# A change to a kernel

A Trainium2 kernel in raw Bass. Each change is traced through the code before it is run; then its result is given, and at the end why.

## The inputs

From the reference program:

~~~python
kernel_name = 'mk_adj_resnorm_d2_adj_r2_402dfb'
_drawn_inputs = setup_inputs
def setup_inputs(seed: int=0):
    np.random.seed(seed)
    _w = jnp.asarray
    def _rec_inputs():
        import jax
        import jax.numpy as jnp
        _gk = jax.random.key(seed)
        x = -0.0005207 + 1.001 * jax.random.normal(jax.random.fold_in(_gk, 1), (8192, 128), jnp.float32)
        _a = jax.random.bernoulli(jax.random.fold_in(_gk, 2), 0.000976562, (8192, 8192))
        _a = jnp.logical_or(_a, jnp.swapaxes(_a, -1, -2))
        _a = jnp.logical_or(_a, jnp.eye(8192, dtype=bool))
        _af = _a.astype(jnp.float32)
        _af = _af * jax.random.uniform(jax.random.fold_in(_gk, 3), (8192, 8192), jnp.float32, 0.05, 1)
        adj = _af
        return (x, adj)
    x, adj = _rec_inputs()
    def _L0_gnn_setup():
        import jax, jax.numpy as jnp
        import numpy as np
        N = 8192
        F_IN = 128
        F_OUT = 128
        key = jax.random.key(seed)
        k1, k2, k3, k4 = jax.random.split(key, 4)
        x = jax.random.normal(k1, (N, F_IN), dtype=jnp.float32)
        adj = jax.random.uniform(k2, (N, N), dtype=jnp.float32)
        bound = 1.0 / np.sqrt(2 * F_IN)
        W = jax.random.uniform(k3, (F_OUT, 2 * F_IN), minval=-bound, maxval=bound, dtype=jnp.float32)
        b = jax.random.uniform(k4, (F_OUT,), minval=-bound, maxval=bound, dtype=jnp.float32)
        return {'x': x, 'adj': adj, 'W': W, 'b': b}
    _L0_gnn_all = _L0_gnn_setup()
    _L0_gnn_in = {k: v for k, v in _L0_gnn_all.items() if k in ('W', 'b')}
    del _L0_gnn_all
    def _L1_gnn_setup():
        import jax, jax.numpy as jnp
        import numpy as np
        N = 4096
        IN_DIM = 128
        OUT_DIM = 128
        EDGE_P = 0.002
        key = jax.random.key(seed)
        k1, k2, k3, k4 = jax.random.split(key, 4)
        H = jax.random.normal(k1, (N, IN_DIM), dtype=jnp.float32)
        A = (jax.random.uniform(k2, (N, N)) < EDGE_P).astype(jnp.float32)
        limit = np.sqrt(6.0 / (IN_DIM + OUT_DIM)).astype(np.float32)
        W = jax.random.uniform(k3, (OUT_DIM, IN_DIM), minval=-limit, maxval=limit, dtype=jnp.float32)
        bound = 1.0 / np.sqrt(IN_DIM)
        b = jax.random.uniform(k4, (OUT_DIM,), minval=-bound, maxval=bound, dtype=jnp.float32)
        return {'H': H, 'A': A, 'W': W, 'b': b}
    _L1_gnn_all = _L1_gnn_setup()
    _L1_gnn_in = {k: v for k, v in _L1_gnn_all.items() if k in ('W', 'b')}
    del _L1_gnn_all
    return {'x': x, 'adj': adj, 'L0_gnn_W': _L0_gnn_in['W'], 'L0_gnn_b': _L0_gnn_in['b'], 'L1_gnn_W': _L1_gnn_in['W'], 'L1_gnn_b': _L1_gnn_in['b']}
def setup_inputs(seed=0):
    import zlib
    import numpy as np
    out = dict(_drawn_inputs(seed))
    spreads = {}
    factors = {}
    for name, (base, spread) in spreads.items():
        noise = np.random.default_rng([zlib.crc32(name.encode()), seed]).standard_normal(out[name].shape)
        drawn = base * np.exp(spread * noise) if base else spread * noise
        out[name] = jnp.asarray(drawn.astype(out[name].dtype))
    for name, factor in factors.items():
        out[name] = (out[name] * factor).astype(out[name].dtype)
    return out
~~~

## The kernel

This version passes the check below.

~~~python
import concourse.bass as bass
from concourse import mybir
from contextlib import ExitStack
P = 128
F = 128
MB = 512
KC = MB // P
NB = 16
SB = 4
TILE = KC * MB
RAW = 4
STAGED = 4
AHEAD = 3
LAST = F - 1
EPS = 1e-5
TINY = 1.2e-38
def row_steps(row):
    s, r = divmod(row, SB)
    fresh = [("F", row, j) for j in range(SB * s, NB)]
    double = [("D", row, j) for j in range(SB * s)]
    late = [("L", SB * u + r, SB * (s - 1) + v) for u in range(s) for v in range(SB)]
    mixed = fresh[:8]
    for n, step in enumerate(double):
        mixed += [step, late[n]] + fresh[8 + n:9 + n]
    return mixed + fresh[8 + len(double):]
def last_steps():
    c = NB - SB
    head = [(0, c), (0, c + 1), (0, c + 2), (1, c), (1, c + 1), (1, c + 2), (2, c), (0, c + 3), (2, c + 1),
            (1, c + 3), (2, c + 2), (2, c + 3)]
    return [("X", *at) for at in head + [(i, j) for i in range(3, NB) for j in range(c, NB)]]
STEPS = [step for row in range(NB) for step in row_steps(row)] + last_steps()
COUNT = len(STEPS)
END0 = [max(t for t, (kind, i, _) in enumerate(STEPS) if i == row and kind in "FD") for row in range(NB)]
OWN = {row: max(t for t, (kind, i, _) in enumerate(STEPS) if i == row and kind == "D") for row in range(SB, NB)}
END1 = [max(t for t, (kind, i, _) in enumerate(STEPS) if i == row and kind == "X") for row in range(NB)]
LATE = [t for t, (kind, _, _) in enumerate(STEPS) if kind == "L"]
GROUPS = [LATE[n:n + SB] for n in range(0, len(LATE), SB)]
SCALE = [7] * (NB - 1) + [6]
DIAGONAL = [t for t, (kind, i, j) in enumerate(STEPS) if kind in "LX" and i == j]
def two_layers(nc, tiles, x_t, w0_t, w1_t, b0, b1, eye, out):
    fp32, fp32r = mybir.dt.float32, mybir.dt.float32r
    ALU, ACT = mybir.AluOpType, mybir.ActivationFunctionType
    x1_spill = nc.dram_tensor("x1_spill", (NB, P, MB), fp32, kind="Internal").ap()
    low_spill = nc.dram_tensor("low_spill", (NB, P, MB), fp32, kind="Internal").ap()
    out_v = out.rearrange("(i c p) f -> i p c f", c=KC, p=P)
    def ended0(t):
        return [row for row in range(NB) if END0[row] == t]
    def scaled(t):
        return [row for row in range(NB) if END0[row] + SCALE[row] == t]
    def owned(t):
        return [row for row in OWN if OWN[row] == t]
    def ended1(t):
        return [row for row in range(NB) if END1[row] == t]
    def grouped(t):
        return [n for n in range(len(GROUPS)) if GROUPS[n][-1] == t]
    ctx = ExitStack()
    with ctx:
        def sb(name, shape, dt=fp32):
            return ctx.enter_context(nc.sbuf_tensor(name, shape, dt))
        def pb(name):
            return ctx.enter_context(nc.psum_tensor(name, [P, MB], fp32))
        def sem(name):
            return ctx.enter_context(nc.semaphore(name))
        def chunked(t):
            return t.rearrange("p (c f) -> p c f", c=KC)
        z_hi = sb("z_hi", [P, NB, KC, F], fp32r)
        z_lo = sb("z_lo", [P, NB, KC, F], fp32r)
        g_hi = sb("g_hi", [P, NB, KC, F], fp32r)
        g_lo = sb("g_lo", [P, NB, KC, F], fp32r)
        a_hi = sb("a_hi", [P, 2, KC, MB], fp32r)
        a_lo = sb("a_lo", [P, 2, KC, MB], fp32r)
        raw = sb("raw", [P, RAW * TILE + MB])
        acc_t = sb("acc_t", [P, MB])
        wide = sb("wide", [P, MB])
        h = sb("h", [P, MB])
        x1 = sb("x1", [P, MB])
        low_own = sb("low_own", [P, MB])
        low_late = raw[:, RAW * TILE:RAW * TILE + MB]
        wn_t = sb("wn_t", [P, F])
        ws_t = sb("ws_t", [P, F])
        w1c = sb("w1c", [P, F])
        ident = sb("ident", [P, P])
        not_last = sb("not_last", [P, 1])
        b0_col = sb("b0_col", [P, 1])
        b0_last = sb("b0_last", [P, 1])
        eps = sb("eps", [P, KC])
        minus_one = sb("minus_one", [P, KC])
        minus_half = sb("minus_half", [P, 2 * KC])
        stats = sb("stats", [P, KC, 6])
        mean_var = sb("mean_var", [P, KC, 2])
        deg_pos = sb("deg_pos", [P, KC])
        pow_in = sb("pow_in", [P, 2 * KC])
        pow_out = sb("pow_out", [P, 2 * KC])
        g_scale = sb("g_scale", [P, KC])
        dinv = sb("dinv", [P, NB * KC])
        mean_var2 = sb("mean_var2", [P, 3, KC, 2])
        pow_in2 = sb("pow_in2", [P, KC])
        rstd2 = sb("rstd2", [P, 3, KC])
        shift2 = sb("shift2", [P, 3, KC])
        h_v, x1_v, g_raw = chunked(h[:, :]), chunked(x1[:, :]), chunked(wide[:, :])
        averager, w1_raw, b1_row = (low_own[:, n * F:(n + 1) * F] for n in range(3))
        staged = [h[:, :], x1[:, :], low_own[:, :], low_late]
        x1_back = z_hi[:, :, :, :].bitcast(fp32)
        low_back = z_lo[:, :, :, :].bitcast(fp32).rearrange("p j c f -> p j (c f)")
        sum_t = [acc_t, wide]
        relu_v = chunked(low_late)
        h2 = [chunked(t[:, :]) for t in (h, x1, low_own)]
        acc0, acc1, own, ps_tr, late0, late1 = (pb(n) for n in ("acc0", "acc1", "own", "ps_tr", "late0", "late1"))
        acc = [acc0, acc1]
        late = [late0, late1]
        ps_z = [chunked(t[:, :]) for t in (late0, late1, ps_tr, own)]
        last_sum = [acc0, own, acc1]
        ps_out = [chunked(t[:, :]) for t in late]
        tr_v = chunked(ps_tr[:, :])
        s_wnld, s_wn = sem("wn_loaded"), sem("wn_shifted")
        s_const, s_fill = sem("const_loaded"), sem("constants_filled")
        s_w, s_w1fill, s_w1ld, s_mean, s_w1 = (sem(n) for n in ("ws_ready", "w1_room_filled", "w1_loaded",
                                                                "w1_mean_in_psum", "w1_centred"))
        s_xs = [sem(f"x_staged{n}") for n in range(STAGED)]
        s_zp, s_zh, s_z = sem("z_in_psum"), sem("z_hi_ready"), sem("z_ready")
        s_raw = [sem(f"raw_loaded{n}") for n in range(RAW)]
        s_diag = sem("one_added")
        s_hi, s_lo = sem("a_hi_ready"), sem("a_lo_ready")
        s_hifree, s_lofree = sem("a_hi_multiplied"), sem("a_lo_multiplied")
        s_xt, s_row, s_oa = sem("x_t_loaded"), sem("layer0_row_done"), sem("acc_t_ready")
        s_tr, s_h, s_stat = sem("h_in_psum"), sem("h_ready"), sem("stats_ready")
        s_rstd, s_gr, s_gh, s_g = sem("powers_ready"), sem("g_raw_ready"), sem("g_hi_ready"), sem("g_ready")
        s_x1, s_x1st = sem("x1_ready"), sem("x1_stored")
        s_own, s_ownst = sem("own_low_copied"), sem("own_low_stored")
        s_sum, s_latest = sem("late_low_copied"), sem("late_low_stored")
        s_x1back, s_x1last = sem("x1_back"), sem("last_x1_moved")
        s_lowback, s_lowlast = sem("low_back"), sem("last_low_back")
        s_lowfull = [sem(f"full_low{u}_back") for u in range(NB // SB - 1)]
        s_acc, s_pj, s_relu = sem("row_sum_ready"), sem("row_projected"), sem("relu_ready")
        s_res, s_stat2, s_rstd2 = sem("residual_added"), sem("last_stats_ready"), sem("last_powers_ready")
        s_y = sem("y_ready")
        s_yst = [sem(f"y_stored{n}") for n in range(3)]
        s_ylast = sem("last_y_stored")
        s_dve, s_pool = sem("dve_step"), sem("pool_step")
        block = ctx.enter_context(nc.Block())
        @block.sync
        def _(sp):
            def load_x(j):
                if j >= STAGED:
                    sp.wait_ge(s_zp, j - STAGED + 1)
                sp.dma_start(staged[j % STAGED], x_t[:, j * MB:(j + 1) * MB]).then_inc(s_xs[j % STAGED], 16)
            sp.dma_start(wn_t[:, :], w0_t[F:2 * F, :]).then_inc(s_wnld, 16)
            load_x(0)
            for t, (_, row, col) in enumerate(STEPS):
                if t >= RAW:
                    sp.wait_ge(s_lo, t - RAW + 1)
                n = t % RAW
                sp.dma_start(raw[:, n * TILE:(n + 1) * TILE], tiles[row * NB + col, :, :]).then_inc(s_raw[n], 16)
                if t == 0:
                    load_x(1)
                    load_x(2)
                elif t + 2 < NB:
                    load_x(t + 2)
            sp.wait_ge(s_y, NB)
            n = (NB - 1) % 3
            sp.dma_start(out_v[NB - 1, :, :, :], h2[n]).then_inc(s_ylast, 16)
            for n in range(3):
                sp.wait_ge(s_yst[n], 16 * len(range(n, NB - 1, 3)))
            sp.wait_ge(s_ylast, 16)
        @block.scalar
        def _(act):
            def round_z(j):
                act.wait_ge(s_zp, j + 1)
                nc.scalar.activation(z_hi[:, j, :, 0:LAST], ps_z[j % len(ps_z)][:, :, 0:LAST], ACT.Copy
                                     ).then_inc(s_zh, 1)
            def round_tile(t):
                n = t % RAW
                act.wait_ge(s_raw[n], 16 * (t // RAW + 1))
                if t in DIAGONAL:
                    act.wait_ge(s_diag, DIAGONAL.index(t) + 1)
                if t >= 2:
                    act.wait_ge(s_hifree, t - 1)
                    act.wait_ge(s_lo, t - 1)
                nc.scalar.activation(a_hi[:, t % 2, :, :],
                                     raw[:, n * TILE:(n + 1) * TILE].rearrange("p (c m) -> p c m", c=KC),
                                     ACT.Copy).then_inc(s_hi, 1)
            def copy_row(row):
                act.wait_ge(s_row, row + 1)
                nc.scalar.activation(acc_t[:, :], acc[row % 2][:, :], ACT.Identity, bias=b0_col[:, 0:1]
                                     ).then_inc(s_oa, 1)
            def copy_own(row):
                act.wait_ge(s_lofree, OWN[row] + 1)
                if row == SB:
                    act.wait_ge(s_w1, 1)
                else:
                    act.wait_ge(s_ownst, 16 * (row - SB))
                nc.scalar.activation(low_own[:, :], own[:, :], ACT.Copy).then_inc(s_own, 1)
            def fetch_h(row):
                act.wait_ge(s_tr, row + 1)
                if row > 0:
                    act.wait_ge(s_x1, row)
                nc.scalar.activation(h_v[:, :, 0:LAST], tr_v[:, :, 0:LAST], ACT.Copy).then_inc(s_h, 1)
            def round_g(row):
                act.wait_ge(s_gr, row + 1)
                nc.scalar.activation(g_hi[:, row, :, :], g_raw, ACT.Copy).then_inc(s_gh, 1)
            def relu(row):
                act.wait_ge(s_pj, row + 1)
                if row == 0:
                    act.wait_ge(s_latest, 16 * len(GROUPS))
                else:
                    act.wait_ge(s_res, row)
                for c in range(KC):
                    k = row * KC + c
                    done = nc.scalar.activation(relu_v[:, c, :], ps_out[row % 2][:, c, :], ACT.Relu,
                                                scale=dinv[:, k:k + 1])
                done.then_inc(s_relu, 1)
            def finish(row):
                act.wait_ge(s_rstd2, row + 1)
                n = row % 3
                for c in range(KC):
                    done = nc.scalar.activation(h2[n][:, c, :], h2[n][:, c, :], ACT.Identity,
                                                bias=shift2[:, n, c:c + 1], scale=rstd2[:, n, c:c + 1])
                done.then_inc(s_y, 1)
            for j in range(AHEAD):
                round_z(j)
            for t in range(COUNT + 9):
                if t < COUNT:
                    round_tile(t)
                if 2 <= t and t + 1 < NB:
                    round_z(t + 1)
                for row in ended0(t - 2):
                    copy_row(row)
                for row in owned(t - 2):
                    copy_own(row)
                for row in ended0(t - 3):
                    fetch_h(row)
                for row in ended1(t - 3):
                    relu(row)
                for row in scaled(t - 1):
                    round_g(row)
                for row in ended1(t - 8):
                    finish(row)
        @block.vector
        def _(dve):
            def step_done(op, n):
                op.then_inc(s_dve, 1)
                dve.wait_ge(s_dve, n)
            dve.wait_ge(s_wnld, 16)
            nc.vector.tensor_scalar(wn_t[:, 0:LAST], wn_t[:, 0:LAST], wn_t[:, LAST:F], None, ALU.subtract
                                    ).then_inc(s_wn, 1)
            nc.vector.memset(z_hi[:, :, :, LAST:F].bitcast(fp32), 1.0)
            nc.vector.memset(z_lo[:, :, :, LAST:F].bitcast(fp32), 0.0)
            nc.vector.memset(eps[:, :], EPS)
            nc.vector.memset(minus_one[:, :], -1.0)
            nc.vector.memset(minus_half[:, :], -0.5).then_inc(s_fill, 1)
            def rest_of_z(j):
                dve.wait_ge(s_zh, j + 1)
                nc.vector.tensor_tensor(z_lo[:, j, :, 0:LAST], ps_z[j % len(ps_z)][:, :, 0:LAST],
                                        z_hi[:, j, :, 0:LAST].bitcast(fp32), ALU.subtract).then_inc(s_z, 1)
            def prepare_self():
                dve.wait_ge(s_const, 4 * 16)
                nc.vector.tensor_scalar(ws_t[:, 0:LAST], ws_t[:, 0:LAST], ws_t[:, LAST:F], None, ALU.subtract)
                nc.vector.tensor_scalar(not_last[:, :], ident[:, LAST:P], -1.0, 1.0, ALU.mult, ALU.add)
                step_done(nc.vector.tensor_scalar(b0_col[:, :], b0_col[:, :], b0_last[:, 0:1], None, ALU.subtract), 1)
                nc.vector.tensor_tensor(b0_col[:, :], b0_col[:, :], ident[:, LAST:P], ALU.add)
                step_done(nc.vector.memset(ws_t[:, LAST:F], 0.0), 2)
                step_done(nc.vector.tensor_tensor(ws_t[:, 0:LAST], ws_t[:, 0:LAST], ident[:, 0:LAST], ALU.add), 3)
                nc.vector.tensor_scalar(ws_t[:, 0:LAST], ws_t[:, 0:LAST], ident[:, LAST:P], None, ALU.subtract
                                        ).then_inc(s_w, 1)
            def room_for_w1():
                nc.vector.memset(h_v[:, :, LAST:F], 0.0)
                nc.vector.memset(averager, 1.0 / F)
                nc.vector.memset(b1_row, 0.0).then_inc(s_w1fill, 1)
            START = 4
            def centre_w1():
                dve.wait_ge(s_mean, 1)
                step_done(nc.vector.tensor_tensor(w1c[:, :], w1_raw, own[:, 0:F], ALU.subtract), START + 1)
                nc.vector.scalar_tensor_tensor(w1c[:, :], w1c[:, :], not_last[:, 0:1], b1_row, ALU.mult, ALU.add
                                               ).then_inc(s_w1, 1)
            def add_one(t):
                n = t % RAW
                dve.wait_ge(s_raw[n], 16 * (t // RAW + 1))
                across = raw[:, n * TILE:n * TILE + KC * (MB + P)].rearrange("p (c m) -> p c m", c=KC)[:, :, 0:P]
                nc.vector.tensor_tensor(across, across, ident[:, :].unsqueeze(1).to_broadcast([P, KC, P]), ALU.add
                                        ).then_inc(s_diag, 1)
            def rest_of_tile(t):
                dve.wait_ge(s_hi, t + 1)
                if t >= 2:
                    dve.wait_ge(s_lofree, t - 1)
                n = t % RAW
                nc.vector.tensor_tensor(a_lo[:, t % 2, :, :],
                                        raw[:, n * TILE:(n + 1) * TILE].rearrange("p (c m) -> p c m", c=KC),
                                        a_hi[:, t % 2, :, :].bitcast(fp32), ALU.subtract).then_inc(s_lo, 1)
            def statistics(from_h, into, step, signal):
                for c in range(KC):
                    done = nc.vector.bn_stats(stats[:, c, :], from_h[:, c, :])
                step_done(done, step)
                for c in range(KC):
                    done = nc.vector.bn_aggr(into[:, c, :], stats[:, c, :])
                done.then_inc(signal, 1)
            def measure(row):
                dve.wait_ge(s_h, row + 1)
                dve.wait_ge(s_w1fill, 1)
                if row > 0:
                    dve.wait_ge(s_rstd, row)
                nc.vector.tensor_scalar(deg_pos[:, :], tr_v[:, :, LAST], 0.0, None, ALU.is_gt)
                nc.vector.tensor_scalar(pow_in[:, KC:2 * KC], tr_v[:, :, LAST], TINY, None, ALU.max)
                statistics(h_v, mean_var, START + row + (row > 0), s_stat)
            def scale_g(row):
                dve.wait_ge(s_rstd, row + 1)
                nc.vector.tensor_tensor(g_raw[:, :, 0:LAST], h_v[:, :, 0:LAST],
                                        g_scale[:, :].unsqueeze(2).to_broadcast([P, KC, LAST]), ALU.mult
                                        ).then_inc(s_gr, 1)
            def rest_of_g(row):
                dve.wait_ge(s_gh, row + 1)
                nc.vector.tensor_tensor(g_lo[:, row, :, :], g_raw, g_hi[:, row, :, :].bitcast(fp32), ALU.subtract
                                        ).then_inc(s_g, 1)
            def normalise(row):
                if row > 0:
                    dve.wait_ge(s_x1st, 16 * row)
                for c in range(KC):
                    done = nc.vector.tensor_scalar(x1_v[:, c, :], h_v[:, c, :], mean_var[:, c, 0:1],
                                                   pow_out[:, c:c + 1], ALU.subtract, ALU.mult)
                done.then_inc(s_x1, 1)
            def copy_late(n):
                dve.wait_ge(s_lofree, GROUPS[n][-1] + 1)
                if n > 0:
                    dve.wait_ge(s_latest, 16 * n)
                nc.vector.tensor_copy(low_late, late[n % 2][:, :]).then_inc(s_sum, 1)
            def add_low(row):
                dve.wait_ge(s_lofree, END1[row] + 1)
                if row == 0:
                    dve.wait_ge(s_lowback, 16 * (NB - NB // SB))
                elif row == NB - 1:
                    dve.wait_ge(s_lowlast, 16)
                elif row % SB == SB - 1:
                    dve.wait_ge(s_lowfull[row // SB], 16)
                if row >= 2:
                    dve.wait_ge(s_pj, row - 1)
                nc.vector.tensor_tensor(sum_t[row % 2][:, :], last_sum[row % 3][:, :], low_back[:, row, :], ALU.add
                                        ).then_inc(s_acc, 1)
            def residual(row):
                dve.wait_ge(s_relu, row + 1)
                if row >= 3:
                    dve.wait_ge(s_yst[row % 3], 16 * (row // 3))
                elif row == 2:
                    dve.wait_ge(s_ownst, 16 * (NB - SB))
                elif row == 1:
                    dve.wait_ge(s_x1last, 16)
                else:
                    dve.wait_ge(s_x1back, 16 * (NB - 1))
                nc.vector.tensor_tensor(h2[row % 3], relu_v, x1_back[:, row, :, :], ALU.add).then_inc(s_res, 1)
            def measure_last(row):
                dve.wait_ge(s_res, row + 1)
                statistics(h2[row % 3], mean_var2[:, row % 3, :, :], START + NB + row + 1, s_stat2)
            for j in range(AHEAD):
                rest_of_z(j)
            for t in range(COUNT + 5):
                if t < COUNT:
                    rest_of_tile(t)
                if t + 2 in DIAGONAL:
                    add_one(t + 2)
                if 2 <= t and t + 1 < NB:
                    rest_of_z(t + 1)
                if t == 6:
                    prepare_self()
                if t == NB + 1:
                    room_for_w1()
                if t == NB + 8:
                    centre_w1()
                for row in ended1(t - 1):
                    add_low(row)
                for n in grouped(t - 2):
                    copy_late(n)
                for row in ended0(t - 3):
                    measure(row)
                for row in ended1(t - 3):
                    residual(row)
                for row in ended1(t - 4):
                    measure_last(row)
                for row in scaled(t):
                    scale_g(row)
                for row in scaled(t - 1):
                    rest_of_g(row)
                for row in scaled(t - 2):
                    normalise(row)
        @block.gpsimd
        def _(pool):
            pool.wait_ge(s_zp, 3)
            pool.dma_start(ws_t[:, :], w0_t[0:F, :]).then_inc(s_const, 16)
            pool.dma_start(ident[:, :], eye).then_inc(s_const, 16)
            pool.dma_start(b0_col[:, :], b0).then_inc(s_const, 16)
            pool.dma_start(b0_last[:, :], b0[LAST:F, :].to_broadcast([P, 1])).then_inc(s_const, 16)
            pool.dma_start(wide[:, :], x_t[:, 0:MB]).then_inc(s_xt, 16)
            pool.wait_ge(s_fill, 1)
            def load_w1():
                pool.wait_ge(s_w1fill, 1)
                pool.dma_start(w1_raw, w1_t).then_inc(s_w1ld, 16)
                pool.dma_start(b1_row[LAST:F, :], b1).then_inc(s_w1ld, 16)
            def powers(row):
                pool.wait_ge(s_stat, row + 1)
                nc.gpsimd.tensor_tensor(pow_in[:, 0:KC], mean_var[:, :, 1], eps[:, :], ALU.add).then_inc(s_pool, 1)
                pool.wait_ge(s_pool, 3 * row + 1)
                nc.gpsimd.tensor_tensor(pow_out[:, :], pow_in[:, :], minus_half[:, :], ALU.pow).then_inc(s_pool, 1)
                pool.wait_ge(s_pool, 3 * row + 2)
                at = dinv[:, row * KC:(row + 1) * KC]
                nc.gpsimd.tensor_tensor(at, pow_out[:, KC:2 * KC], deg_pos[:, :], ALU.mult).then_inc(s_pool, 1)
                pool.wait_ge(s_pool, 3 * row + 3)
                nc.gpsimd.tensor_copy(g_raw[:, :, LAST], at)
                nc.gpsimd.tensor_tensor(g_scale[:, :], pow_out[:, 0:KC], at, ALU.mult).then_inc(s_rstd, 1)
            def store_own(row):
                pool.wait_ge(s_own, row - SB + 1)
                pool.dma_start(low_spill[row, :, :], low_own[:, :]).then_inc(s_ownst, 16)
            def store_x1(row):
                pool.wait_ge(s_x1, row + 1)
                pool.dma_start(x1_spill[row, :, :], x1[:, :]).then_inc(s_x1st, 16)
            def load_xt(row):
                pool.wait_ge(s_g, row)
                pool.dma_start(wide[:, :], x_t[:, row * MB:(row + 1) * MB]).then_inc(s_xt, 16)
            def store_late(n):
                row = STEPS[GROUPS[n][0]][1]
                pool.wait_ge(s_sum, n + 1)
                if n < SB:
                    pool.dma_start(low_spill[row, :, :], low_late).then_inc(s_latest, 16)
                else:
                    pool.wait_ge(s_latest, 16 * n)
                    if row >= SB:
                        pool.wait_ge(s_ownst, 16 * (row - SB + 1))
                    pool.dma_start(low_spill[row, :, :], low_late, accum_op=ALU.add).then_inc(s_latest, 16)
            def x1_back_in(t, col):
                pool.wait_ge(s_lofree, t + 1)
                pool.wait_ge(s_x1st, 16 * (col + 1))
                pool.dma_start(x1_back[:, col, :, :].rearrange("p c f -> p (c f)"), x1_spill[col, :, :]
                               ).then_inc(s_x1back, 16)
            def low_back_in(t, col, groups, signal):
                pool.wait_ge(s_lofree, t + 1)
                pool.wait_ge(s_latest, 16 * groups)
                if col >= SB:
                    pool.wait_ge(s_ownst, 16 * (col - SB + 1))
                pool.dma_start(low_back[:, col, :], low_spill[col, :, :]).then_inc(signal, 16)
            def move_last_x1():
                pool.wait_ge(s_x1, NB)
                pool.dma_start(x1_back[:, NB - 1, :, :].rearrange("p c f -> p (c f)"), x1[:, :]
                               ).then_inc(s_x1last, 16)
            def powers_last(row):
                n = row % 3
                pool.wait_ge(s_stat2, row + 1)
                nc.gpsimd.tensor_tensor(pow_in2[:, :], mean_var2[:, n, :, 1], eps[:, :], ALU.add)
                nc.gpsimd.tensor_tensor(shift2[:, n, :], mean_var2[:, n, :, 0], minus_one[:, :], ALU.mult
                                        ).then_inc(s_pool, 1)
                pool.wait_ge(s_pool, 3 * NB + 2 * row + 1)
                nc.gpsimd.tensor_tensor(rstd2[:, n, :], pow_in2[:, :], minus_half[:, 0:KC], ALU.pow
                                        ).then_inc(s_pool, 1)
                pool.wait_ge(s_pool, 3 * NB + 2 * row + 2)
                nc.gpsimd.tensor_tensor(shift2[:, n, :], shift2[:, n, :], rstd2[:, n, :], ALU.mult
                                        ).then_inc(s_rstd2, 1)
            def store_y(row):
                pool.wait_ge(s_y, row + 1)
                pool.dma_start(out_v[row, :, :, :], h2[row % 3]).then_inc(s_yst[row % 3], 16)
            held = [(t, col) for t, (kind, row, col) in enumerate(STEPS) if row == NB - 1 and kind in "FD"]
            held_by = {col: t for t, col in held}
            full = {SB * u + SB - 1: len(GROUPS) - NB // SB + 2 + u for u in range(NB // SB - 1)}
            for t in range(COUNT + 9):
                if t == NB + 1:
                    load_w1()
                for row in owned(t - 2):
                    store_own(row)
                for n in grouped(t - 2):
                    store_late(n)
                for row in ended0(t - 3):
                    powers(row)
                for row in scaled(t - 2):
                    store_x1(row)
                    if row + 1 < NB:
                        load_xt(row + 1)
                    else:
                        move_last_x1()
                for at, col in held:
                    if t == max(at + 2, END0[NB - 2] + 9) and col < NB - 1:
                        x1_back_in(at, col)
                        if col not in full:
                            low_back_in(at, col, len(GROUPS) - NB // SB + 1, s_lowback)
                for col in full:
                    if t == GROUPS[full[col] - 1][-1] + 5:
                        low_back_in(held_by[col], col, full[col], s_lowfull[col // SB])
                if t == END0[NB - 1] + 4:
                    low_back_in(END0[NB - 1], NB - 1, len(GROUPS), s_lowlast)
                for row in ended1(t - 4):
                    powers_last(row)
                for row in ended1(t - 8):
                    if row < NB - 1:
                        store_y(row)
        @block.tensor
        def _(pe):
            pe.wait_ge(s_wn, 1)
            def project_x(j):
                pe.wait_ge(s_xs[j % STAGED], 16 * (j // STAGED + 1))
                if j >= len(ps_z):
                    pe.wait_ge(s_z, j - len(ps_z) + 1)
                for c in range(KC):
                    done = nc.tensor.matmul(ps_z[j % len(ps_z)][:, c, :], staged[j % STAGED][:, c * P:(c + 1) * P],
                                            wn_t[:, :], start=True, stop=True)
                done.then_inc(s_zp, 1)
            def high(bank, t, hi, lo, first):
                for c in range(KC):
                    for part in (lo, hi):
                        done = nc.tensor.matmul(bank[:, :], part[:, c, :], a_hi[:, t % 2, c, :],
                                                start=first and c == 0 and part is lo, stop=False)
                return done
            def low(bank, t, hi, final):
                for c in range(KC):
                    done = nc.tensor.matmul(bank[:, :], hi[:, c, :], a_lo[:, t % 2, c, :], start=False,
                                            stop=final and c == KC - 1)
                return done
            def add_x(row):
                if row == 0:
                    pe.wait_ge(s_w, 1)
                pe.wait_ge(s_xt, 16 * (row + 1))
                nc.tensor.matmul(acc[row % 2][:, :], ws_t[:, :], wide[:, :], start=False, stop=True
                                 ).then_inc(s_row, 1)
            def turn_row(row):
                pe.wait_ge(s_oa, row + 1)
                if row > 0:
                    pe.wait_ge(s_stat, row)
                for c in range(KC):
                    done = nc.tensor.transpose(ps_tr[:, c * P:(c + 1) * P], acc_t[:, c * P:(c + 1) * P], ident[:, :])
                done.then_inc(s_tr, 1)
            def mean_of_w1():
                pe.wait_ge(s_w1ld, 2 * 16)
                nc.tensor.matmul(own[:, 0:F], averager, w1_raw, start=True, stop=True).then_inc(s_mean, 1)
            def project_row(row):
                pe.wait_ge(s_acc, row + 1)
                if row < 2:
                    pe.wait_ge(s_sum, len(GROUPS))
                else:
                    pe.wait_ge(s_relu, row - 1)
                for c in range(KC):
                    done = nc.tensor.matmul(ps_out[row % 2][:, c, :], sum_t[row % 2][:, c * P:(c + 1) * P], w1c[:, :],
                                            start=True, stop=True)
                done.then_inc(s_pj, 1)
            def layer0_tile(t, row, col, double):
                if t in (0, END0[row - 1] + 1, END0[row - 1] + 2) and row >= 2:
                    pe.wait_ge(s_oa, row - 1)
                if row == 0:
                    pe.wait_ge(s_z, col + 1)
                pe.wait_ge(s_hi, t + 1)
                z = z_hi[:, col, :, :], z_lo[:, col, :, :]
                g = g_hi[:, col, :, :], g_lo[:, col, :, :]
                opens = STEPS[t - 1][1] != row and STEPS[t][2] == SB * (row // SB)
                done = high(acc[row % 2], t, *z, opens or t == 0)
                if double:
                    if col == 0:
                        if row == SB:
                            pe.wait_ge(s_w1, 1)
                        else:
                            pe.wait_ge(s_own, row - SB)
                    if row % SB == 0:
                        pe.wait_ge(s_g, col + 1)
                    done = high(own, t, *g, col == 0)
                done.then_inc(s_hifree, 1)
                pe.wait_ge(s_lo, t + 1)
                done = low(acc[row % 2], t, z[0], False)
                if double:
                    done = low(own, t, g[0], t == OWN[row])
                done.then_inc(s_lofree, 1)
                if t == END0[row]:
                    add_x(row)
            def late_tile(t, col):
                n, v = divmod(LATE.index(t), SB)
                if v == 0 and n >= 2:
                    pe.wait_ge(s_sum, n - 1)
                pe.wait_ge(s_g, col + 1)
                pe.wait_ge(s_hi, t + 1)
                high(late[n % 2], t, g_hi[:, col, :, :], g_lo[:, col, :, :], v == 0).then_inc(s_hifree, 1)
                pe.wait_ge(s_lo, t + 1)
                low(late[n % 2], t, g_hi[:, col, :, :], v == SB - 1).then_inc(s_lofree, 1)
            def last_tile(t, row, col):
                bank = last_sum[row % 3]
                if col == NB - SB:
                    if row == 1:
                        pe.wait_ge(s_own, NB - SB)
                    elif row == 2:
                        pe.wait_ge(s_oa, NB)
                    elif row >= 3:
                        pe.wait_ge(s_acc, row - 2)
                if row < 3:
                    pe.wait_ge(s_g, col + 1)
                pe.wait_ge(s_hi, t + 1)
                high(bank, t, g_hi[:, col, :, :], g_lo[:, col, :, :], col == NB - SB).then_inc(s_hifree, 1)
                pe.wait_ge(s_lo, t + 1)
                low(bank, t, g_hi[:, col, :, :], col == NB - 1).then_inc(s_lofree, 1)
            for j in range(AHEAD):
                project_x(j)
            for t in range(COUNT + 2):
                if t < COUNT:
                    kind, row, col = STEPS[t]
                    if kind in "FD":
                        layer0_tile(t, row, col, kind == "D")
                    elif kind == "L":
                        late_tile(t, col)
                    else:
                        last_tile(t, row, col)
                if t + AHEAD < NB:
                    project_x(t + AHEAD)
                if t == NB + 6:
                    mean_of_w1()
                for row in ended0(t - 1):
                    turn_row(row)
                for row in ended1(t - 1):
                    project_row(row)
def kernel(x, adj, L0_gnn_W, L0_gnn_b, L1_gnn_W, L1_gnn_b):
    import numpy as np
    import concourse.bacc as bacc
    from concourse.bass_utils import run_bass_kernel_spmd
    x, adj, w0, w1, b0, b1 = (np.asarray(a) for a in (x, adj, L0_gnn_W, L1_gnn_W, L0_gnn_b, L1_gnn_b))
    n, nb = x.shape[0], x.shape[0] // MB
    tiles = adj.reshape(nb, MB, nb, KC, P).transpose(0, 2, 4, 3, 1)
    arrays = {
        "tiles": np.ascontiguousarray(tiles).reshape(nb * nb, P, KC * MB),
        "x_t": np.ascontiguousarray(x.T),
        "w0_t": np.ascontiguousarray(w0.T),
        "w1_t": np.ascontiguousarray(w1.T),
        "b0": np.ascontiguousarray(b0.reshape(F, 1)),
        "b1": np.ascontiguousarray(b1.reshape(1, F)),
        "eye": np.eye(P, dtype=np.float32),
    }
    nc = bacc.Bacc("TRN2", target_bir_lowering=False, num_devices=1)
    fp32 = mybir.dt.float32
    args = [nc.dram_tensor(name, a.shape, fp32, kind="ExternalInput").ap() for name, a in arrays.items()]
    out = nc.dram_tensor("out", (n, F), fp32, kind="ExternalOutput").ap()
    two_layers(nc, *args, out)
    result = run_bass_kernel_spmd(nc, [arrays], core_ids=[0])
    return result.results[0]["out"]
~~~

## The check

Each version is built for the chip and then run in the instruction-level simulator with its race detector on. The run must end, and the outputs must be finite and agree with the reference within bounds. A version can fail by a data race, a semaphore race, a deadlock, NaN or inf, wrong values, a read of memory that it has not written, or a refusal by the build. The simulator fills memory that was never written with NaN and refuses most reads of bytes that still belong to an earlier tile.

## Change 1, to the kernel above

~~~diff
--- before.py
+++ after.py
@@ -19,10 +19,7 @@
     fresh = [("F", row, j) for j in range(SB * s, NB)]
     double = [("D", row, j) for j in range(SB * s)]
     late = [("L", SB * u + r, SB * (s - 1) + v) for u in range(s) for v in range(SB)]
-    mixed = fresh[:8]
-    for n, step in enumerate(double):
-        mixed += [step, late[n]] + fresh[8 + n:9 + n]
-    return mixed + fresh[8 + len(double):]
+    return fresh + double + late
 def last_steps():
     c = NB - SB
     head = [(0, c), (0, c + 1), (0, c + 2), (1, c), (1, c + 1), (1, c + 2), (2, c), (0, c + 3), (2, c + 1),
@@ -454,6 +451,7 @@
                 pool.dma_start(out_v[row, :, :, :], h2[row % 3]).then_inc(s_yst[row % 3], 16)
             held = [(t, col) for t, (kind, row, col) in enumerate(STEPS) if row == NB - 1 and kind in "FD"]
             held_by = {col: t for t, col in held}
+            stored = GROUPS[len(GROUPS) - NB // SB][-1]
             full = {SB * u + SB - 1: len(GROUPS) - NB // SB + 2 + u for u in range(NB // SB - 1)}
             for t in range(COUNT + 9):
                 if t == NB + 1:
@@ -471,14 +469,14 @@
                     else:
                         move_last_x1()
                 for at, col in held:
-                    if t == max(at + 2, END0[NB - 2] + 9) and col < NB - 1:
+                    if t == max(at + 2, stored + 4) and col < NB - 1:
                         x1_back_in(at, col)
                         if col not in full:
                             low_back_in(at, col, len(GROUPS) - NB // SB + 1, s_lowback)
                 for col in full:
                     if t == GROUPS[full[col] - 1][-1] + 5:
                         low_back_in(held_by[col], col, full[col], s_lowfull[col // SB])
-                if t == END0[NB - 1] + 4:
+                if t == GROUPS[-1][-1] + 5:
                     low_back_in(END0[NB - 1], NB - 1, len(GROUPS), s_lowlast)
                 for row in ended1(t - 4):
                     powers_last(row)
~~~

### Trace

1. Diff, in order.
- `row_steps` now returns `fresh + double + late`. This moves `END0`, `OWN`, `LATE`, `GROUPS`, `DIAGONAL` and so every schedule keyed on them: banks `acc`, `own`, `late`, buffers `low_late`, `low_own`, `h`, `wide`, `raw`.
- `stored = GROUPS[20][-1]` is a new name.
- The `held` trigger becomes `max(at + 2, stored + 4)`: writes into `z_hi`/`z_lo` columns.
- The `s_lowlast` trigger becomes `GROUPS[-1][-1] + 5`.

2. Numbers. Rows 0-3 have no D or L and stay identical (t 0-63), so the x projection and w1 setup are untouched. Row 4 is 64-83 with END0=OWN=79 and late 80-83. Row 8 is 144-167. Row 12 is 240-267, END0=255, late 256-267. Row 15 is 324-351: fresh 324-327, double 328-339, late 340-351. X starts at 352. There are 24 groups in the same order.

3. Does `acc` lose its reuse guard? `if t in (0, END0[row - 1] + 1, END0[row - 1] + 2)` guarded a row's first tile. Row 5 starts at 84 while END0[4]+1=80 is a late tile, so no `s_oa` wait is emitted for rows 5-15. However, `turn_row(4)` runs on PE at t=80 and does `pe.wait_ge(s_oa, row + 1)`, that is 5. Row 5 needs only copy_row(3), value 4. The stronger wait precedes tile 84 in PE's own stream. For row 15, turn_row(14) at 312 waits 15 before tile 324. Rows 2-4 start at END0+1 and keep the guard. The lost wait is redundant.

4. Does `opens` still fire? `STEPS[t - 1][1] != row`: before row 5 the previous step is late with row index 0. Before row 13 it is row 8. A late index has remainder (row-1)%4, so it never equals row. Start flags are right; `own` opens at col 0 and `late` at v=0, four consecutive tiles per group.

5. Late groups now follow every four tiles. For row 12, groups 12, 13, 14 end at 259, 263, 267; copies are at DVE 261, 265, 269 and stores at Pool 261, 265, 269. PE tile 264 waits `s_sum` for group 12, issued at DVE 261. That needs only `s_hi` 262, hence PE tile 259, so there is no cycle. `copy_late` waits `s_latest` 16*n before overwriting `low_late`; each accumulate waits all earlier stores, as the Trainium skill on DMA requires of accumulates to shared bytes. Between copies the PE fills the other late bank.

6. Could Pool block that chain? Before store 265 it runs powers(12) at 258 (DVE measure 258), store_x1(12) and load_xt(13) at 264 (normalise at DVE 264, rest_of_g at 263). All precede DVE 265. `add_x(13)` at 283 needs that load, which comes earlier. Nothing circular appears.

7. `copy_own` now follows `copy_row` in one ACT trip. At 257 it waits `s_lofree` 256, given by PE tile 255, and an older `s_ownst`. The next row's col 0 waits `s_own`. turn_row(12) at PE 256 needs copy_row at ACT 257, whose round_tile needs only tile 255 multiplied. This closes.

8. g availability: row 8 needs col 7 at tile 159, and rest_of_g(7) is at DVE 147. Row 12 needs col 11 at 255; rest_of_g(11) is at 239. X needs col 15 at 359; it is ready at 346. Late tiles wait `s_g` themselves.

9. Return loads: `stored` is group 20, last tile 323, so the trigger is 327 for cols 12 and 13, 328 for 14, then 330-341 for 0-11. Each of cols 0-14 fires once. store_late(20) is issued at Pool 325 and store_x1(14) at 320, both ahead of waits `16 * 21` and `16 * 15`. `s_lofree` at+1 frees that column of z for good, since X and L use g.

10. Does group 20 suffice? Groups 21-23 touch rows 3, 7, 11 only, which are `full`. Those loads fire at 348, 352, 356, after stores 345, 349, 353, with waits for 22, 23, 24 groups. Twelve others sum to `s_lowback` 192, as add_low(0) expects.

11. Last low: the old END0+4=343 would wait for 24 groups before Pool issued them; 351+5=356 follows store 353. store_own(15) at 341 meets its 192. The new trigger avoids that hang.

12. Tail: X row 0 reopens `acc0` after turn_row(14) waited `s_oa` 15; row 1 waits `s_own` 12, row 2 `s_oa` 16. relu(0) waits all 24 late stores before reusing `low_late`; project_row(0) waits `s_sum` 24. `DIAGONAL` stays ascending, and its add_one runs two tiles early after the raw load issued on `s_lo`.

13. Weighing: no fault survived. The riskiest access is row 5's first write into `acc[1]` without its guard, closed by `pe.wait_ge(s_oa, row + 1)` in `turn_row`. Only summation order changes numerically. A pass is forecast.

Verdict before the run: it passes the check (chance of passing: 90 in 100).

### Result

The version passed the check. It also gave the right result on a Trainium2 chip.

## Why change 1 passed

A near version deadlocked:

~~~text
DeadlockException: Deadlock detected!
simulate(): machine quiescent with 15 timeline(s) still parked — deadlock:
  Core 0: PL waits for an instruction of its own.
  Core 0: PL is stuck at I-5382 (EventSemaphore, just before kernel.py:432): late_low_stored (Sem140) is 336 and must be >= 384. PL I-5386 (DMACopy, kernel.py:421) would add 16, but comes 3 instructions after this wait, on the same engine; 2 more instructions would add to it.
  Core 0: SP is stuck at I-786 (DMACopy, kernel.py:150): a_lo_ready (Sem122) is 350 and must be >= 351. DVE I-4515 (TensorTensor, kernel.py:283) would add 1, but comes 2 instructions after I-4512, where DVE is stuck; 65 more instructions would add to it.
[cut]
~~~

From that version to this one:

~~~diff
--- before.py
+++ after.py
@@ -452,4 +452,5 @@
             held = [(t, col) for t, (kind, row, col) in enumerate(STEPS) if row == NB - 1 and kind in "FD"]
             held_by = {col: t for t, col in held}
+            stored = GROUPS[len(GROUPS) - NB // SB][-1]
             full = {SB * u + SB - 1: len(GROUPS) - NB // SB + 2 + u for u in range(NB // SB - 1)}
             for t in range(COUNT + 9):
@@ -469,5 +470,5 @@
                         move_last_x1()
                 for at, col in held:
-                    if t == max(at + 2, END0[NB - 2] + 9) and col < NB - 1:
+                    if t == max(at + 2, stored + 4) and col < NB - 1:
                         x1_back_in(at, col)
                         if col not in full:
@@ -476,5 +477,5 @@
                     if t == GROUPS[full[col] - 1][-1] + 5:
                         low_back_in(held_by[col], col, full[col], s_lowfull[col // SB])
-                if t == END0[NB - 1] + 4:
+                if t == GROUPS[-1][-1] + 5:
                     low_back_in(END0[NB - 1], NB - 1, len(GROUPS), s_lowlast)
                 for row in ended1(t - 4):
~~~

The easiest place to break is Pool's reload of `low_spill[15]`. `low_back_in(END0[NB - 1], NB - 1, len(GROUPS), s_lowlast)` waits for `s_latest` 16 * 24 = 384. With late tiles now last, row 15 has `END0` = 339 and groups 21, 22 and 23 end at 343, 347 and 351. Pool issues their stores at trips 345, 349 and 353. `if t == GROUPS[-1][-1] + 5` places the reload at 356, after all three.

The near version kept `END0[NB - 1] + 4`, which is 343. Only 21 groups were stored by then: 21 * 16 = 336, the value in the message. The message puts the adding DMA 3 instructions later on the same engine with 2 more behind it, which are the three missing stores. An engine cannot pass its own wait; that rule is in the message, and the Trainium skill calls the GpSimd queue strict FIFO.

DVE is likely parked in `copy_late(22)`, which needs `s_latest` 352; the message does not name its wait. It fits `a_lo_ready` 350, since `rest_of_tile(349)` precedes that copy.

The `stored + 4` edit was not what cured it. The old trigger gives 326 for column 12, already after store 20 at trip 325; that version alone was not run.

The trace in hindsight. Step 11 decided it: trip 343 asks for 24 groups before Pool issues the last three stores, exactly the near version's hang.

Two side claims are too narrow. Step 5, "needs only `s_hi` 262": `copy_late(12)` also waits `s_lofree` 260 and `s_latest` 192. Step 7, "needs only tile 255 multiplied": `round_tile(257)` also waits `s_raw[1]` and `s_lo` 256. Neither extra wait closes a cycle.

The remaining numbers recount correctly, among them row 15 at 324-351, reloads at 327 to 341, 348, 352 and 356, and 192 for `s_lowback`. The pass settles step 3's doubt about the skipped `s_oa` guard: `turn_row` waits for more. No step rests on left-out lines.

To carry over. When a reorder of steps moves the producers of a counted semaphore, recompute the trip of every wait on that count by the engine that issues the increments, and check that it issues all the needed increments before the wait.
